# A change to a kernel

A Trainium2 kernel in raw Bass. Each change is traced through the code before it is run; then its result is given, and at the end why.

## The inputs

From the reference program:

~~~python
kernel_name = 'mk_gps_d2_gnn_r8_07d691'
~~~

The reference program's inputs, by name, type and shape:

~~~text
x: float32 [2000, 256]
src: int32 [64000]
dst: int32 [64000]
edge_attr_128: float32 [64000, 128]
edge_attr_16: float32 [64000, 16]
edge_attr_4: float32 [64000, 4]
edge_weight: float32 [64000]
L0_gnn_w1: float32 [256, 64]
L0_gnn_b1: float32 [64]
L0_gnn_kw1: float32 [128, 32]
L0_gnn_kb1: float32 [32]
L0_gnn_kw2: float32 [32, 4160]
L0_gnn_kb2: float32 [4160]
L0_gnn_w2: float32 [64, 256]
L0_gnn_b2: float32 [256]
L0_gnn_g_in: float32 [256]
L0_gnn_be_in: float32 [256]
L0_gnn_m_in: float32 [256]
L0_gnn_v_in: float32 [256]
L0_gnn_g_msg: float32 [64]
L0_gnn_be_msg: float32 [64]
L0_gnn_m_msg: float32 [64]
L0_gnn_v_msg: float32 [64]
L0_gnn_g_upd: float32 [64]
L0_gnn_be_upd: float32 [64]
L0_gnn_m_upd: float32 [64]
L0_gnn_v_upd: float32 [64]
L0_gnn_g_out: float32 [256]
L0_gnn_be_out: float32 [256]
L0_gnn_m_out: float32 [256]
L0_gnn_v_out: float32 [256]
L0_mix_w_qkv: float32 [256, 768]
L0_mix_b_qkv: float32 [768]
L0_mix_kln_g: float32 [32]
L0_mix_kln_b: float32 [32]
L0_mix_vln_g: float32 [32]
L0_mix_vln_b: float32 [32]
L0_mix_w1: float32 [256, 256]
L0_mix_b1: float32 [256]
L0_mix_w2: float32 [256, 256]
L0_mix_b2: float32 [256]
L0_ffn_weight: float32 [256, 256]
L0_ffn_bias: float32 [256]
L1_gnn_W_up0: float32 [64, 64]
L1_gnn_W_up1: float32 [64, 64]
L1_gnn_M1: float32 [16, 64]
L1_gnn_M2: float32 [64, 64]
L1_gnn_M3: float32 [64, 64]
L1_gnn_M4: float32 [64, 256]
L1_gnn_W_lin0: float32 [64, 64]
L1_gnn_W_lin1: float32 [64, 64]
L1_gnn_Wsc0: float32 [64, 64]
L1_gnn_Wsc1: float32 [64, 64]
L1_gnn_Wc0: float32 [64, 5]
L1_gnn_Wc1: float32 [64, 4]
L1_gnn_WB0: float32 [64, 64]
L1_gnn_WB1: float32 [64, 64]
L1_gnn_gamma0: float32 [64]
L1_gnn_beta0: float32 [64]
L1_gnn_gamma1: float32 [64]
L1_mix_Wqkv: float32 [1536, 256]
L1_mix_Wout: float32 [256, 512]
L1_mix_bout: float32 [256]
L1_ffn_attention_mask: float32 [8, 1, 1, 512]
L1_ffn_wr: float32 [256, 1]
L1_ffn_br: float32 [1]
L1_ffn_w1: float32 [256, 1024]
L1_ffn_b1: float32 [1024]
L1_ffn_w2: float32 [1024, 256]
L1_ffn_b2: float32 [256]
~~~

## The kernel

This version passes the check below. Parts that the changes do not touch are left out, as marked.

~~~python
from contextlib import ExitStack
import concourse.bass as bass
from concourse import mybir
F32 = mybir.dt.float32
I32 = mybir.dt.int32
F32R = mybir.dt.float32r
BF16 = mybir.dt.bfloat16
ALU = mybir.AluOpType
ACT = mybir.ActivationFunctionType
AX = mybir.AxisListType
P = 128
N, D, E = 2000, 256, 64000
NT = (N + P - 1) // P
NPAD = NT * P
LAST = N - (NT - 1) * P
ET = E // P
WIN = 8
NW = N + WIN
H = 64
KH = 32
GR = 5
QT = ET // 4
QB = 5
NB = QT // QB
XT_ = QT + 2
CH = H + 1 + KH
MIX0 = 4
LEAD = 8
AAT = MIX0 + 4 * NT + 6
H1AT = [AAT + 4 + 2 * i for i in range(8)]
MOAT = [H1AT[-1] + 2 + 3 * i for i in range(8)]
ETP = 512
ROUND = 24
ROUNDS = -(-ET // ROUND)
QR = ROUND // 4
NQ = ROUNDS * QR
NO = NQ // 2
MLPS = 3 * NO + 4
RBS = ROUNDS + 1
OCT = 8 * P
NSLOT = 3
NCH = 500
EPS = 1e-5
SMALL = 1720
NA = 5
ARENA = 32256
RING = 7744
SEL = N // 2 - 1
class Area:
    def __init__(self, tensor, start, end):
        self.tensor, self.at, self.end = tensor, start, end
    def take(self, n):
        a = self.at
        self.at += n
        assert self.at <= self.end, (self.at, self.end)
        return self.tensor[:, a:a + n]
def build(nc, A, out):
    ctx = ExitStack()
    with ctx:
        def sb(name, cols, dt=F32, parts=P):
            return ctx.enter_context(nc.sbuf_tensor(name, [parts, cols], dt))
        def sem(name):
            return ctx.enter_context(nc.semaphore(name))
        arena = sb("arena", ARENA)
        ring = sb("ring", RING)
        XT = sb("XT", 2 * NPAD)[:, :].rearrange("p (k n) -> p k n", k=2)
# ... lines 67 to 69 left out
        LO = sb("LO", ET)
# ... lines 71 to 75 left out
        npassI = sb("npassI", 2, I32, 1)
        W2S = sb("W2S", 16 * H)[:, :].rearrange("p (q j) -> p q j", q=16)
        wfT = sb("wfT", 512)[:, :].rearrange("p (k c) -> p k c", k=2)
        ps = ctx.enter_context(nc.psum_tensor("ps", [P, 8, 512], F32))
        sm = Area(small, 0, SMALL)
        ident = sm.take(P)
# ... lines 82 to 87 left out
        bnv = sm.take(30).rearrange("p (v c) -> p v c", v=5)
        bns = sm.take(6)
        bnb = sm.take(6)
        bnt = sm.take(6)
        ones = sm.take(P)
        w1g = sm.take(2 * H).rearrange("p (k h) -> p k h", k=2)
# ... lines 94 to 118 left out
        def rows(off):
            return arena[:, off:off + NT * D].rearrange("p (t d) -> p t d", d=D)
        def cols(off, k=2):
            return arena[:, off:off + k * NPAD].rearrange("p (k n) -> p k n", k=k)
        YT = cols(0)
        ROW = rows(4096)
        YROW = rows(8192)
        LT = cols(12288)
        H1T = LT
        MO = cols(4096)
        MT = arena[0:H, 16384:16384 + NPAD]
        EA = arena[:, 8192:9728].rearrange("p (g e) -> p g e", g=3)
        KC = arena[:, 9728:11264].rearrange("p (b g c) -> p b g c", b=3, c=32)
        SQ = arena[:, 11264:11776]
        RT = arena[:, 11776:12032].rearrange("p (g e) -> p g e", g=2)
        AF = arena[:, 12032:12032 + 2 * CH].rearrange("p (g c) -> p g c", g=2)
        OU = arena[:, 18432:23552].rearrange("p (b q e) -> p b q e", b=2, q=16)
        RM = arena[:, 23552:25600].rearrange("p (b t q w) -> p b t q w", b=2, t=4, q=KH)
        MROW = arena[:, 26624:26624 + NT * H].rearrange("p (t h) -> p t h", h=H)
# ... lines 138 to 144 left out
        VS = a1.take(NT * 16)
        r0 = Area(ring, 0, RING)
        MR = r0.take(4 * 4 * CH).rearrange("p (g t c) -> p g t c", g=4, t=4)
        SW = r0.take(2 * 20 * 32).rearrange("p (b t w) -> p b t w", b=2, t=20)
        AFT = r0.take(2 * 160).rearrange("p (b e) -> p b e", b=2)
        UB = r0.take(2 * 160).rearrange("p (b e) -> p b e", b=2)
        U = arena[:, 18432:18432 + NPAD]
# ... lines 152 to 154 left out
        KVM = r0.take(2 * P).rearrange("p (g c) -> p g c", g=2)
        AM = r0.take(512).rearrange("p (g c) -> p g c", g=2)
        GM = r0.take(512).rearrange("p (g c) -> p g c", g=2)
# ... lines 158 to 161 left out
        span = sm.take(2)
# ... lines 163 to 171 left out
        UPR = rows(26752)
# ... lines 173 to 184 left out
        Q = a3.take(2 * 4 * 8 * H).rearrange("p (g s c) -> p g s c", g=2, s=4)
        EV = a3.take(2 * 9 * H).rearrange("p (g b c) -> p g b c", g=2, c=H)
        SS = a3.take(3 * 8 * 32).rearrange("p (o s k w) -> p o s k w", o=3, s=8, k=4)
        OH = a3.take(8 * WIN).rearrange("p (s w) -> p s w", s=8)
# ... lines 189 to 192 left out
        RBF = a3b.take(3 * OCT // 2).rearrange("p (g e) -> p g e", g=3)
        r3 = Area(ring, 0, 2432)
        shv = r3.take(ETP * 4).rearrange("p (t k) -> p t k", k=4)
        AR = arena[:, 18432:22528].rearrange("p (t b c) -> p t b c", b=4, c=64)
        BR = arena[:, 26752:30848].rearrange("p (t b c) -> p t b c", b=4, c=64)
        TMP = [arena[:, 22528 + 512 * i:23040 + 512 * i].rearrange("p (t c) -> p t c", c=64) for i in range(4)]
        BT = cols(12320)
        Y1 = cols(8192)
        OT = cols(18432)
        HT = cols(12320, 8)
        WB = arena[:, 28704:28704 + NPAD]
# ... lines 204 to 211 left out
        fb2 = r4.take(256)
        fw1 = ring[:, 0:2048].rearrange("p (k c) -> p k c", k=2)
        fw2 = r4.take(2048).rearrange("p (m c) -> p m c", m=8)
        OUTR = XT.rearrange("p k n -> p (k n)").rearrange("p (t d) -> p t d", d=D)
        junk = XT[:, 0, 0:N]
        mtab = nc.dram_tensor("mtab", [NPAD, H], F32, kind="Internal").ap()
        utab = nc.dram_tensor("utab", [NPAD, D], F32, kind="Internal").ap()
        lod = nc.dram_tensor("lod", [ET], F32, kind="Internal").ap()
        S = {n: sem(n) for n in (
            "s_zero", "s_idx", "s_const", "s_x", "s_w0", "s_lod", "s_lo", "s_npass", "s_dve", "s_span",
            "s_bnvar", "s_bnstd", "s_bn", "s_lt", "s_msg", "s_mt", "s_mtr", "s_mrow", "s_mtab",
            "s_wc", "s_kv", "s_kvc", "s_mx", "s_vstd", "s_kvt", "s_kvm", "s_A", "s_Am",
            "s_G", "s_Gm", "s_bv", "s_bvm", "s_h1", "s_h1e", "s_mm", "s_moe", "s_mo",
            "s_e", "s_relu", "s_tr", "s_rc", "s_mask", "s_seg", "s_oc", "s_aff", "s_ae", "s_con", "s_conc",
            "s_rmw", "s_step", "s_base",
            "s_u", "s_ue", "s_o0", "s_w1", "s_ff", "s_up", "s_upr", "s_utab", "s_w4", "s_fw1",
            "s_k1", "s_k1q", "s_v1", "s_v1q", "s_v1s", "s_v1std", "s_rk1", "s_v1n", "s_kvt1", "s_vnf",
            "s_kvm1", "s_A1", "s_Am1", "s_G1", "s_Gm1",
            "s_y1", "s_y1e", "s_acc1", "s_mlp", "s_silu", "s_tpw", "s_prod", "s_seg1", "s_ev", "s_turn", "s_rmw1", "s_oh",
            "s_ar", "s_are", "s_b", "s_bt", "s_bte", "s_o", "s_oe", "s_nr", "s_nre", "s_nvar", "s_nstd",
            "s_wb", "s_wbe", "s_wct", "s_wcol", "s_hh", "s_he", "s_yy", "s_out", "s_store", "s_base1")}
        lnr = [[sem(f"{w}{n}") for n in range(4)] for w in ("rowT", "row", "lnvar", "lnstd", "lny", "colT", "col", "xt")]
        rowT, row, lnvar, lnstd, lny, colT, col, xtd = lnr
        gath = [sem(f"gath{k}") for k in range(4)]
        eal = [sem(f"eal{k}") for k in range(3)]
        rbl = [sem(f"rbl{k}") for k in range(3)]
        g1l = [sem(f"g1l{k}") for k in range(NSLOT)]
        block = ctx.enter_context(nc.Block())
        NLOAD = {}
        def fills(n, of, slots):
            return len(range(n % slots, of, slots))
        turned = ps[:, 5, 0:32 * NA]
        pick = ident.rearrange("p (t k w) -> p k t w", t=4, k=4)
        def sums(t):
            return turned.rearrange("p (h w) -> p h w", h=NA)[:, :, WIN * t:WIN * t + WIN]
        def half_of(c):
            return slice(c % 2 * H, (c % 2 + 1) * H)
        def vload(eng):
            eng.wait_ge(S["s_npass"], 1)
            return eng.value_load(npassI[0:1, 0:1], min_val=1, max_val=N // WIN + 1)
        @block.sync
        def _(sp):
            def ld(dst, a, s):
                NLOAD[s] = NLOAD.get(s, 0) + 1
                return sp.dma_start(dst, a).then_inc(S[s], 16)
            ld(drI, A["dst_r"], "s_idx")
            ld(dstI, A["dst_l"], "s_idx")
            sp.wait_ge(S["s_zero"], 2)
            ld(ROW[:, 0:NT - 1, :], A["x"][0:(NT - 1) * P, :].rearrange("(t p) d -> p t d", p=P), "s_x")
            ld(ROW[0:LAST, NT - 1, :], A["x"][(NT - 1) * P:N, :], "s_x")
            ld(ident, A["ident"], "s_const")
            ld(iota8, A["iota8"], "s_const")
            ld(bnv.rearrange("p v c -> p (v c)"), A["bnv"], "s_const")
            ld(ones, A["ones"], "s_const")
            ld(src[:, :], A["src_l"], "s_const")
            ld(ewt[:, :], A["ew"], "s_const")
            ld(mask32, A["mask32"], "s_const")
            ld(w1g.rearrange("p k h -> p (k h)"), A["w1g"], "s_const")
            for d_, n_ in ((kw1, "kw1"), (kb1c, "kb1c"), (idd, "idd"), (w2g, "w2g"), (wV[0:CH, :], "wV"),
                           (bq, "bq"), (b1c, "b1c"), (b2c, "b2c"), (bfc, "bfc"), (boc, "boc"),
                           (l1v.rearrange("p v c -> p (v c)"), "l1v"), (brc, "brc"), (fb1, "fb1"), (wr, "wr"),
                           (bkvr, "bkvr"), (gkv, "gkv"), (bkv, "bkv"),
# ... lines 274 to 278 left out
            for k in range(2):
                ld(XT[:, k, 0:N], A["xT"][k * P:(k + 1) * P, :], "s_w0")
            sp.wait_ge(S["s_span"], 1)
            sp.dma_start(lod.rearrange("(p q) -> p q", q=4), lohi[0:125, 0:4]).then_inc(S["s_lod"], 16)
            sp.wait_ge(S["s_lod"], 16)
            sp.dma_start(LO[:, :], lod.rearrange("(a n) -> a n", a=1).broadcast_to([P, ET])).then_inc(S["s_lo"], 16)
            sp.wait_ge(S["s_mrow"], 2)
            sp.dma_start(mtab.rearrange("(t p) h -> p t h", p=P), MROW).then_inc(S["s_mtab"], 16)
            npass = vload(sp)
            sp.wait_ge(colT[0], 8)
            with sp.Fori(0, npass) as j:
                for n in range(QT):
                    sp.wait_ge(S["s_e"], j * QT + max(n - 3, -1) + 2)
                    sp.dma_start(EA[:, n % 3, :], A["eaT"][:, n * 512:(n + 1) * 512]).then_inc(eal[n % 3], 16)
                for k in range(3):
# ... lines 294 to 330 left out
        def _(pool):
            npass = vload(pool)
            pool.wait_ge(S["s_mtab"], 16)
            with pool.Fori(0, npass) as j:
                for n in range(QT):
                    pool.wait_ge(S["s_seg"], j * QT + max(n - 4, -1) + 2)
                    pool.sem_inc(S["s_step"], 1)
                    for k in range(4):
# ... lines 339 to 354 left out
        def _(act):
            def rows_and_std(v):
                if v:
                    for i in range(NT // 2):
                        act.wait_ge(rowT[v], i + 1)
                        act.activation(ROW[:, 2 * i:2 * i + 2, :].rearrange("p t d -> p (t d)"),
                                       ps[:, 4 + i % 4, :], ACT.Copy).then_inc(row[v], 1)
                act.wait_ge(lnvar[v], 1)
                act.activation(std, var, ACT.Sqrt).then_inc(lnstd[v], 1)
            def cols_out(v):
                for i in range(NT // 2):
                    c, k = divmod(i, 2)
                    act.wait_ge(colT[v], i + 1)
                    act.activation(YT[:, k, 512 * c:512 * c + 512], ps[:, i % 4, :], ACT.Copy).then_inc(col[v], 1)
            act.wait_ge(S["s_bnvar"], 1)
            act.activation(bns, bnt, ACT.Sqrt).then_inc(S["s_bnstd"], 1)
            rows_and_std(0)
            cols_out(0)
            act.wait_ge(col[0], 8)
            act.wait_ge(S["s_bn"], 1)
            for k in range(2):
                act.activation(LT[:, k, :], YT[:, k, :], ACT.Relu, bias=bnb[:, k:k + 1],
                               scale=bns[:, k:k + 1]).then_inc(S["s_lt"], 1)
            for c in range(4):
                act.wait_ge(S["s_msg"], c + 1)
                act.activation(MT[:, 512 * c:512 * c + 512], ps[0:H, c, :], ACT.Relu, bias=bnb[0:H, 2:3],
                               scale=bns[0:H, 2:3]).then_inc(S["s_mt"], 1)
            act.sem_inc(S["s_relu"], 1)
            act.sem_inc(S["s_rc"], 1)
            act.sem_inc(S["s_oc"], 1)
            act.sem_inc(S["s_ae"], 1)
            act.sem_inc(S["s_conc"], 1)
            act.wait_ge(S["s_w0"], 16 * NLOAD["s_w0"])
            npass = vload(act)
            def relu(j, n):
                act.wait_ge(S["s_e"], j * QT + n + 2)
                act.wait_ge(S["s_tr"], j * QT + max(n - 2, -1) + 2)
                act.activation(RT[:, n % 2, :], ps[:, 0, 0:P], ACT.Relu, bias=kb1c[:, 0:1]).then_inc(S["s_relu"], 1)
            def edges(j, n):
                act.wait_ge(S["s_tr"], j * QT + n + 2)
                act.wait_ge(S["s_seg"], j * QT + max(n - 4, -1) + 2)
                act.activation(MR[:, n % 4, :, H + 1:], ps[:, 1, 0:P].rearrange("p (t q) -> p t q", t=4),
                               ACT.Copy).then_inc(S["s_rc"], 1)
            def affine(j, n):
                act.wait_ge(S["s_aff"], j * XT_ + n + 2)
                ins = None
                if n < QT:
                    ins = act.activation(AF[:, n % 2, :], ps[:, 4, 0:CH], ACT.Copy)
                if n >= 2:
                    b, k = divmod(n - 2, QB)
                    if k == 0:
                        act.wait_ge(S["s_con"], j * NB + max(b - 2, -1) + 2)
                    ins = act.activation(AFT[0:CH, b % 2, 32 * k:32 * k + 32].rearrange("p (t w) -> p t w", t=4),
                                         ps[0:CH, 4, P:2 * P].rearrange("p (t w) -> p t w", t=4)[:, :, 0:WIN], ACT.Copy)
                ins.then_inc(S["s_ae"], 1)
            def outer(j, n):
                b, k = divmod(n, QB)
                act.wait_ge(S["s_seg"], j * QT + n + 2)
                if k == 0:
                    act.wait_ge(S["s_con"], j * NB + max(b - 2, -1) + 2)
                act.activation(OU[:, b % 2, :, 32 * k:32 * k + 32].rearrange("p q (t w) -> p q t w", t=4),
                               ps[:, 2 + n % 2, :].rearrange("p (t q w) -> p q t w", t=4, q=16),
                               ACT.Copy).then_inc(S["s_oc"], 1)
            def contracted(j, b):
                act.wait_ge(S["s_con"], j * NB + b + 2)
                act.wait_ge(S["s_rmw"], (j * NB + max(b - 2, -1) + 1) * 20 + 1)
                act.activation(UB[:, b % 2, :], ps[:, 5, 0:160], ACT.Copy).then_inc(S["s_conc"], 1)
            def mix(j, n):
                t, k = divmod(n - MIX0, 4)
# ... lines 424 to 434 left out
                if n in H1AT:
# ... lines 436 to 440 left out
                    act.activation(H1T[:, o, 512 * c:512 * c + 512], ps[:, 6 + i % 2, :], ACT.Gelu,
                                   bias=bvec[:, o:o + 1]).then_inc(S["s_h1e"], 1)
                if n in MOAT:
                    i = MOAT.index(n)
                    c, o = divmod(i, 2)
                    act.wait_ge(S["s_mm"], j * 8 + i + 1)
                    act.activation(MO[:, o, 512 * c:512 * c + 512], ps[:, 6 + i % 2, :], ACT.Identity,
                                   bias=b2c[:, o:o + 1]).then_inc(S["s_moe"], 1)
            with act.Fori(0, npass) as j:
                for n in range(-3, QT + 7):
# ... lines 451 to 473 left out
            def silu(j, o, layer_):
                act.wait_ge(S["s_mlp"], j * MLPS + 3 * o + layer_ + 10)
                act.activation((R1, R2, R3)[layer_].rearrange("p (b e) -> p b e", b=2), ps[:, 0:2, 0:256],
                               ACT.Silu).then_inc(S["s_silu"], 1)
            def collect(j, n, par):
                act.wait_ge(S["s_seg1"], j * NQ + n + 3)
                act.wait_ge(S["s_turn"], j * (NQ + 1) + n + 1)
                sg = ps[:, 4, :].rearrange("p (b c) -> p b c", c=H)
                act.activation(EV[:, par, 0:4, :], sg[:, 0:4, :], ACT.Copy)
                act.activation(EV[:, par, 4:9:2, :], sg[:, 5:8, :], ACT.Copy)
                act.activation(EV[:, par, 5:8:2, :], sg[:, 4:5, :].broadcast_to([P, 2, H]), ACT.Copy).then_inc(S["s_ev"], 1)
            def squares(u):
                for h in range(8):
                    q = act.activation(SQ1[:, 64 * h:64 * h + 64], ps[:, 6, 64 * h:64 * h + 64], ACT.Square,
                                       accum_out=VS1[:, u, h:h + 1])
                return q
# ... lines 490 to 534 left out
            for i in range(NT // 2):
                act.wait_ge(S["s_ar"], i + 1)
                act.activation(AR[:, 2 * i:2 * i + 2, :, :].rearrange("p t b c -> p (t b c)"), ps[:, 4 + i % 4, :],
                               ACT.Copy).then_inc(S["s_are"], 1)
            def back(i):
                c, k = divmod(i, 2)
                act.wait_ge(S["s_bt"], i + 1)
                act.activation(BT[:, k, 512 * c:512 * c + 512], ps[:, i % 4, :], ACT.Copy).then_inc(S["s_bte"], 1)
            for i in range(4):
                back(i)
            for i in range(8):
                c, o = divmod(i, 2)
                act.wait_ge(S["s_y1"], i + 1)
                act.activation(Y1[:, o, 512 * c:512 * c + 512], ps[:, 4 + i % 4, :], ACT.Identity,
                               bias=boc[:, o:o + 1]).then_inc(S["s_y1e"], 1)
            for i in range(4, 8):
                back(i)
            for i in range(8):
                c, k = divmod(i, 2)
                act.wait_ge(S["s_o"], i + 1)
                act.activation(OT[:, k, 512 * c:512 * c + 512], ps[:, 4 + i % 4, :], ACT.Copy).then_inc(S["s_oe"], 1)
            act.wait_ge(S["s_nvar"], 1)
            act.activation(nrm, nrm, ACT.Sqrt).then_inc(S["s_nstd"], 1)
            rows_and_std(3)
            cols_out(3)
            for c in range(4):
                act.wait_ge(S["s_wb"], c + 1)
                act.activation(WB[:, 512 * c:512 * c + 512], ps[:, 4 + c, :], ACT.Identity,
                               bias=brc[:, 0:1]).then_inc(S["s_wbe"], 1)
            for i in range(32):
                c, m = divmod(i, 8)
                act.wait_ge(S["s_hh"], i + 1)
                act.activation(HT[:, m, 512 * c:512 * c + 512], ps[:, i % 4, :], ACT.Gelu_apprx_tanh,
                               bias=fb1[:, m:m + 1]).then_inc(S["s_he"], 1)
        @block.tensor
        def _(pe):
            def to_rows(v):
                pe.wait_ge(xtd[v], 1)
                for i in range(NT // 2):
                    if v == 3:
                        pe.wait_ge(xtd[v], i // 2 + 1)
                    if i >= 4:
                        pe.wait_ge(row[v], i - 3)
                    for t in range(2):
                        for k in range(2):
                            tr = pe.transpose(ps[:, 4 + i % 4, t * D + k * P:t * D + (k + 1) * P],
                                              XT[:, k, (2 * i + t) * P:(2 * i + t + 1) * P], ident)
                    tr.then_inc(rowT[v], 1)
            def to_cols(v):
                for i in range(NT // 2):
                    c, k = divmod(i, 2)
                    pe.wait_ge(lny[v], 4 * c + 4)
                    if i >= 4:
                        pe.wait_ge(col[v], i - 3)
                    for t in range(4):
                        tr = pe.transpose(ps[:, i % 4, t * P:(t + 1) * P], YROW[:, 4 * c + t, k * P:(k + 1) * P], ident)
                    tr.then_inc(colT[v], 1)
            pe.wait_ge(S["s_const"], 16 * NLOAD["s_const"])
            pe.wait_ge(S["s_idx"], 32)
            pe.wait_ge(S["s_span"], 1)
            pe.transpose(ps[0:1, 7, 0:125], span[0:125, 0:1], ident[0:125, 0:125]).then_inc(S["s_span"], 1)
            to_cols(0)
            for c in range(4):
                pe.wait_ge(S["s_lt"], 2)
                for k in range(2):
                    mm = pe.matmul(ps[0:H, c, :], w1g[:, k, :], LT[:, k, 512 * c:512 * c + 512],
                                   start=(k == 0), stop=(k == 1))
                mm.then_inc(S["s_msg"], 1)
            for i in range(2):
                pe.wait_ge(S["s_mt"], 2 * i + 2)
                for t in range(8):
                    n = 8 * i + t
                    tr = pe.transpose(ps[:, 4 + i, t * H:(t + 1) * H], MT[:, n * P:(n + 1) * P], ident[0:H, 0:H])
                tr.then_inc(S["s_mtr"], 1)
            pe.wait_ge(S["s_w0"], 16 * NLOAD["s_w0"])
            pe.wait_ge(S["s_mrow"], 2)
            pe.sem_inc(S["s_e"], 1)
            pe.sem_inc(S["s_tr"], 1)
            pe.sem_inc(S["s_seg"], 1)
            pe.sem_inc(S["s_aff"], 1)
            pe.sem_inc(S["s_con"], 1)
            npass = vload(pe)
            def edge_net(j, n):
                pe.wait_ge(eal[n % 3], (j * fills(n, QT, 3) + n // 3 + 1) * 16)
                pe.wait_ge(S["s_relu"], j * QT + n + 1)
                for t in range(4):
                    mm = pe.matmul(ps[32 * t:32 * t + 32, 0, 0:P], kw1, EA[:, n % 3, t * P:(t + 1) * P],
                                   start=True, stop=True)
                mm.then_inc(S["s_e"], 1)
            def edge_rows(j, n):
                pe.wait_ge(S["s_relu"], j * QT + n + 2)
                pe.wait_ge(S["s_rc"], j * QT + n + 1)
                pe.wait_ge(S["s_mask"], j * QT + n + 1)
                pe.transpose(ps[:, 1, 0:P], RT[:, n % 2, :], ident).then_inc(S["s_tr"], 1)
            def affine(j, n, part):
                if part == 0:
                    pe.wait_ge(S["s_ae"], j * XT_ + n + 1)
                    if n >= 2:
                        tr = pe.transpose(ps[0:CH, 4, P:2 * P], AF[:, n % 2, :], ident)
                        if n >= QT:
                            tr.then_inc(S["s_aff"], 1)
                elif n < QT:
                    pe.wait_ge(S["s_mask"], j * QT + n + 2)
# ... lines 638 to 642 left out
            def outer(j, n):
                pe.wait_ge(S["s_oc"], j * QT + max(n - 2, -1) + 2)
                for t in range(4):
                    for h in range(2):
                        mm = pe.matmul(ps[h * H:(h + 1) * H, 2 + n % 2, t * P:(t + 1) * P], MR[:, n % 4, t, 0:H],
                                       RM[:, n % 2, t, 16 * h:16 * h + 16, :].rearrange("p q w -> p (q w)"),
                                       start=True, stop=True)
                mm.then_inc(S["s_seg"], 1)
            def contract(j, b, part):
                if part == 0:
                    pe.wait_ge(S["s_oc"], j * QT + b * QB + QB + 1)
                    pe.wait_ge(S["s_ae"], j * XT_ + b * QB + QB + 3)
                    pe.wait_ge(S["s_conc"], j * NB + b + 1)
                    pe.matmul(ps[0:H, 5, 0:160], wV[0:CH, :], AFT[0:CH, b % 2, :], start=True, stop=False)
                for q in range(16)[(0, 6, 12)[part]:(6, 12, 16)[part]]:
                    mm = pe.matmul(ps[q % 2 * H:(q % 2 + 1) * H, 5, 0:160], W2S[:, q, :], OU[:, b % 2, q, :],
                                   start=(q == 1), stop=(q >= 14))
                if part == 2:
                    mm.then_inc(S["s_con"], 1)
# ... lines 662 to 796 left out
            def weights(j, n, quad, octet):
                pe.wait_ge(S["s_prod"], j * NQ + n + 3)
                if octet is not None:
                    pe.wait_ge(S["s_silu"], j * MLPS + 3 * octet + 3)
                for a in range(2):
                    c = (2 * quad + a) * P
                    for h in range(2):
                        hs = slice(h * H, (h + 1) * H)
                        mm = pe.matmul(ps[:, 2 + h, a * D:(a + 1) * D], R3[hs, c:c + P], m4[hs, :], start=True, stop=True)
                mm.then_inc(S["s_tpw"], 1)
            def segment(j, n, par, slot):
                pe.wait_ge(S["s_prod"], j * NQ + n + 4)
                pe.wait_ge(S["s_ev"], j * NQ + n + 2)
                for t in range(4):
                    mm = pe.matmul(ps[32 * t:32 * t + 32, 4, :],
                                   SS[:, slot // 2, slot % 2 * 4 + t, :, :].rearrange("p k w -> p (k w)"),
                                   Q[:, par, t, :], start=True, stop=True)
                mm.then_inc(S["s_seg1"], 1)
            def turn(j, n, par):
                pe.wait_ge(S["s_ev"], j * NQ + n + 3)
                pe.wait_ge(S["s_rmw1"], j * 4 * (NQ + 2) + 4 * (n + 2) + 1)
                for m, (b, k) in enumerate(((7, 3), (5, 2), (4, 1), (0, 0), (2, 0))):
                    tr = pe.matmul(turned[:, 32 * m:32 * m + 32], EV[:, par, b:b + 2, :].rearrange("p b c -> p (b c)"),
                                   pick[:, k, :, :], start=True, stop=True)
                tr.then_inc(S["s_turn"], 1)
# ... lines 822 to 887 left out
            def back(i):
                c, k = divmod(i, 2)
                pe.wait_ge(S["s_b"], c // 2 + 1)
                if i >= 4:
                    pe.wait_ge(S["s_bte"], i - 3)
                for t in range(4):
                    tr = pe.transpose(ps[:, i % 4, t * P:(t + 1) * P],
                                      BR[:, 4 * c + t, 2 * k:2 * k + 2, :].rearrange("p b c -> p (b c)"), ident)
                tr.then_inc(S["s_bt"], 1)
# ... lines 897 to 899 left out
            for i in range(8):
                c, o = divmod(i, 2)
                pe.wait_ge(S["s_are"], i + 5) if i < 4 else pe.wait_ge(S["s_y1e"], i - 3)
                for k in range(2):
                    mm = pe.matmul(ps[:, 4 + i % 4, :], GM1[:, k, o * P:(o + 1) * P], YT[:, k, 512 * c:512 * c + 512],
# ... lines 905 to 908 left out
            for i in range(8):
                c, k = divmod(i, 2)
                pe.wait_ge(S["s_bte"], i + 1)
                pe.wait_ge(S["s_oe"], i - 3) if i >= 4 else pe.wait_ge(S["s_y1e"], i + 5)
                pe.matmul(ps[:, 4 + i % 4, :], bdb[:, k, :], BT[:, k, 512 * c:512 * c + 512], start=True, stop=False)
                pe.matmul(ps[:, 4 + i % 4, :], bds[:, k, :], YT[:, k, 512 * c:512 * c + 512], start=False,
# ... lines 915 to 921 left out
            to_cols(3)
            pe.wait_ge(row[3], 8)
            pe.wait_ge(S["s_fw1"], 16)
            for c in range(4):
                pe.wait_ge(col[3], 2 * c + 2)
                for k in range(2):
                    mm = pe.matmul(ps[:, 4 + c, :], wrb[:, k, :], YT[:, k, 512 * c:512 * c + 512],
                                   start=(k == 0), stop=(k == 1))
                mm.then_inc(S["s_wb"], 1)
            for i in range(4):
                pe.wait_ge(S["s_wbe"], 4)
                for t in range(4):
                    tr = pe.transpose(ps[:, 4 + i, t * P:(t + 1) * P], WB[:, (4 * i + t) * P:(4 * i + t + 1) * P], ident)
                tr.then_inc(S["s_wct"], 1)
            for i in range(32):
                c, m = divmod(i, 8)
# ... lines 938 to 953 left out
        def _(dve):
            links = [0]
            def link(ins):
                links[0] += 1
                ins.then_inc(S["s_dve"], 1)
                dve.wait_ge(S["s_dve"], links[0])
            def layer_norm(v):
                for t in range(NT):
                    if v:
                        dve.wait_ge(row[v], t // 2 + 1)
                    ins = dve.bn_stats(st[:, t, :], ROW[:, t, :])
                link(ins)
                for t in range(NT):
                    ins = dve.bn_aggr(mv[:, t, :], st[:, t, :])
                link(ins)
                dve.tensor_scalar(var, mv[:, :, 1], EPS, None, ALU.add).then_inc(lnvar[v], 1)
                dve.wait_ge(lnstd[v], 1)
                link(dve.reciprocal(rs, std))
                for t in range(NT):
                    dve.tensor_scalar(YROW[:, t, :], ROW[:, t, :], mv[:, t, 0:1], rs[:, t:t + 1],
                                      ALU.subtract, ALU.mult).then_inc(lny[v], 1)
            dve.memset(ROW[:, NT - 1, :], 0.0).then_inc(S["s_zero"], 1)
            dve.memset(XT[:, :, N:NPAD], 0.0).then_inc(S["s_zero"], 1)
            dve.memset(vacc[:, :], 0.0)
            dve.memset(dloc[:, ET:], -1.0)
            dve.memset(baseI[:, :], 0)
            dve.wait_ge(S["s_idx"], 32)
            dve.tensor_copy(dstF[:, :], dstI)
            link(dve.tensor_copy(dr, drI))
            dve.memset(MR[:, :, :, H:H + 1], 1.0)
            dve.memset(SW, 0.0)
            drv = dr.rearrange("p (q e) -> p q e", q=4)
            dve.tensor_reduce(lohi[0:125, 0:4], drv, AX.X, ALU.min)
            link(dve.tensor_reduce(lohi[0:125, 4:8], drv, AX.X, ALU.max))
            link(dve.tensor_tensor(cnt3[0:125, 0, 0:4], lohi[0:125, 4:8], lohi[0:125, 0:4], ALU.subtract))
            dve.tensor_reduce(span[0:125, 0:1], cnt3[0:125, 0, 0:4], AX.X, ALU.max).then_inc(S["s_span"], 1)
            dve.wait_ge(S["s_span"], 2)
            link(dve.tensor_reduce(span[0:1, 1:2], ps[0:1, 7, 0:125], AX.X, ALU.max))
            link(dve.tensor_copy(npassI[0:1, 1:2], span[0:1, 1:2]))
            link(dve.tensor_scalar(npassI[0:1, 1:2], npassI[0:1, 1:2], 3, None, ALU.arith_shift_right))
            dve.tensor_scalar(npassI[0:1, 0:1], npassI[0:1, 1:2], 1, None, ALU.add).then_inc(S["s_npass"], 1)
            dve.wait_ge(S["s_const"], 16 * NLOAD["s_const"])
            dve.tensor_scalar(bnt, bnv[:, 3, :], EPS, None, ALU.add).then_inc(S["s_bnvar"], 1)
            dve.wait_ge(S["s_bnstd"], 1)
            link(dve.reciprocal(bns, bns))
            link(dve.tensor_tensor(bns, bns, bnv[:, 0, :], ALU.mult))
            link(dve.tensor_tensor(bnb, bnv[:, 4, :], bnv[:, 2, :], ALU.subtract))
            link(dve.tensor_tensor(bnb, bnb, bns, ALU.mult))
            dve.tensor_tensor(bnb, bnb, bnv[:, 1, :], ALU.add).then_inc(S["s_bn"], 1)
            dve.wait_ge(S["s_x"], 32)
            layer_norm(0)
            for i in range(2):
                dve.wait_ge(S["s_mtr"], i + 1)
                dve.tensor_copy(MROW[:, 8 * i:8 * i + 8, :].rearrange("p t h -> p (t h)"),
                                ps[:, 4 + i, :]).then_inc(S["s_mrow"], 1)
            def centre(w, g, c):
                wv = w.rearrange("p (g c) -> p g c", c=c)
                m = wmean[0:w.shape[0], 0:g]
                link(dve.tensor_reduce(m, wv, AX.X, ALU.add))
                link(dve.tensor_scalar(m, m, 1.0 / c, None, ALU.mult))
                link(dve.tensor_tensor(wv, wv, m.unsqueeze(2).broadcast_to([w.shape[0], g, c]), ALU.subtract))
            dve.wait_ge(S["s_w0"], 16 * NLOAD["s_w0"])
            for k in range(2):
                centre(wkv[:, k, :], 16, 32)
# ... lines 1018 to 1020 left out
            for k in range(2):
                link(dve.scalar_tensor_tensor(XT[:, k, :], YT[:, k, :], bnb[:, 4 + k:5 + k], XT[:, k, :], ALU.add, ALU.add))
            dve.wait_ge(S["s_lo"], 16)
            link(dve.tensor_copy(base[:, :], LO[:, :]))
            npass = vload(dve)
            regs = [dve.alloc_register(name=f"start{k}") for k in range(GR)]
            def window_starts(t, n):
                dve.load(regs[0:n], baseI[0:1, bass.ds(LEAD + t, n)])
                return [dve.snap(x, min_val=0, max_val=N) for x in regs[0:n]]
            def windows(done):
                dve.tensor_tensor(dloc[:, 0:ET], dstF[:, :], base[:, :], ALU.subtract)
                dve.tensor_copy(baseI[:, LEAD:LEAD + ET], base[0:1, :]).then_inc(S["s_oh"], 1)
                dve.wait_ge(S["s_oh"], done)
            def next_windows(done):
                dve.tensor_scalar(base[:, :], base[:, :], float(WIN), float(N), ALU.add,
                                  ALU.min).then_inc(S["s_oh"], 1)
                dve.wait_ge(S["s_oh"], done)
            dve.sem_inc(S["s_rmw"], 1)
            dve.sem_inc(S["s_mask"], 1)
            with dve.Fori(0, npass) as j:
                per = 2 + 2 * NB
                windows(j * per + 1)
                def select(b):
                    c = j * per + 1 + 2 * b
                    o = SW[:, b % 2, :, 0:WIN]
                    dve.tensor_tensor(o, iota8.unsqueeze(1).broadcast_to([P, 20, WIN]),
                                      dloc[:, 20 * b:20 * b + 20].unsqueeze(2).broadcast_to([P, 20, WIN]),
                                      ALU.is_equal).then_inc(S["s_oh"], 1)
                    dve.wait_ge(S["s_oh"], c + 1)
                    dve.tensor_tensor(o, o, ewt[:, 20 * b:20 * b + 20].unsqueeze(2).broadcast_to([P, 20, WIN]),
                                      ALU.mult).then_inc(S["s_oh"], 1)
                    dve.wait_ge(S["s_oh"], c + 2)
                def masks(n):
                    b, k = divmod(n, QB)
                    dve.wait_ge(S["s_rc"], j * QT + n + 2)
                    dve.wait_ge(S["s_seg"], j * QT + max(n - 2, -1) + 2)
                    dve.tensor_tensor(RM[:, n % 2, :, :, :],
                                      ps[:, 1, 0:P].rearrange("p (t q) -> p t q", t=4).unsqueeze(3).broadcast_to([P, 4, KH, WIN]),
                                      SW[:, b % 2, 4 * k:4 * k + 4, 0:WIN].unsqueeze(2).broadcast_to([P, 4, KH, WIN]),
                                      ALU.mult).then_inc(S["s_mask"], 1)
                def add(b, k, first):
                    if k == 0:
                        dve.wait_ge(S["s_conc"], j * NB + b + 2)
                    v = vacc[:, bass.ds(first[k % 4], WIN)]
                    dve.wait_ge(S["s_rmw"], (j * NB + b) * 20 + k + 1)
                    dve.tensor_tensor(v, v, UB[:, b % 2, WIN * k:WIN * k + WIN], ALU.add).then_inc(S["s_rmw"], 1)
                def mix(n):
# ... lines 1068 to 1072 left out
                    if 0 <= t < NT and k == 1:
                        dve.wait_ge(S["s_kvc"], j * NT + t + 1)
                        dve.tensor_reduce(vs, SQ.rearrange("p (g c) -> p g c", c=32), AX.X, ALU.add).then_inc(S["s_mx"], 1)
                        dve.wait_ge(S["s_mx"], c + 1)
                        dve.tensor_scalar(vs, vs, 1.0 / 32, EPS, ALU.mult, ALU.add).then_inc(S["s_mx"], 1)
# ... lines 1078 to 1151 left out
                def select(t0, o, slot, step):
                    c = b0 + j * per + 1 + 2 * o
                    if step == 0:
                        dve.tensor_tensor(OH, iota8.unsqueeze(1).broadcast_to([P, 8, WIN]),
                                          dloc[:, bass.ds(t0, 8)].unsqueeze(2).broadcast_to([P, 8, WIN]),
                                          ALU.is_equal).then_inc(S["s_oh"], 1)
                    else:
                        dve.wait_ge(S["s_oh"], c + 1)
                        dve.tensor_tensor(SS[:, slot, :, :, :], OH.unsqueeze(2).broadcast_to([P, 8, 4, WIN]),
                                          shv[:, bass.ds(t0, 8), :].unsqueeze(3).broadcast_to([P, 8, 4, WIN]),
                                          ALU.mult).then_inc(S["s_oh"], 1)
                def add1(n, t, first):
                    if t == 0:
                        dve.wait_ge(S["s_turn"], j * (NQ + 1) + n + 3)
                    a = acc1[:, :, bass.ds(first[t], WIN)]
                    dve.wait_ge(S["s_rmw1"], j * 4 * (NQ + 2) + 4 * (n + 2) + t + 1)
                    dve.tensor_tensor(a, a, sums(t), ALU.add).then_inc(S["s_rmw1"], 1)
                def products(par, slot, part):
                    tp = ps[:, 2:4, :].rearrange("p h (a b c) -> p (h a) b c", a=2, b=4)
                    x = G1[:, slot, :, :].rearrange("p s (b c) -> p s b c", b=4)
                    q = Q[:, par, :, :].rearrange("p s (b c) -> p s b c", b=8)
                    if part == 0:
                        return dve.tensor_tensor(q[:, :, 0:5:4, :], tp[:, :, 0:2, :],
                                                 x[:, :, 0:1, :].broadcast_to([P, 4, 2, H]), ALU.mult)
                    return dve.tensor_tensor(q[:, :, 4 * part - 3:4 * part, :],
                                             tp[:, :, part + 1:part + 2, :].broadcast_to([P, 4, 3, H]), x[:, :, 1:4, :],
                                             ALU.mult)
# ... lines 1179 to 1217 left out
            def W(v):
                return wc[:, v, :].unsqueeze(1).broadcast_to([P, NT // 2, 64])
            def tt(o, a, b, op):
                link(dve.tensor_tensor(o, a, b, op))
            for h in range(2):
                A_ = AR[:, h * NT // 2:(h + 1) * NT // 2, :, :]
                B_ = BR[:, h * NT // 2:(h + 1) * NT // 2, :, :]
# ... lines 1225 to 1313 left out
def kernel(**inputs):
# ... lines 1315 to 1317 left out
    I = {k: np.asarray(v) for k, v in inputs.items()}
    perm = np.concatenate([np.arange(64)] + [64 + 3 * np.arange(64) + x for x in range(3)])
    def kt(a):
        k = a.shape[0] // 128
        return np.ascontiguousarray(a.reshape(k, 128, -1).transpose(1, 0, 2).reshape(128, -1))
    def colv(v):
        return np.ascontiguousarray(v.reshape(-1, 128).T)
    def twice(v):
        return np.concatenate([v, v])
    def blocks(parts):
        a = np.zeros((128, 2, 128), np.float32)
        for n, b in enumerate(parts):
            r = 64 * (n % 2)
            a[r:r + 64, n // 2, r:r + 64] = b
        return a.reshape(128, 256)
    A = {}
# ... lines 1334 to 1347 left out
    A["iota8"] = np.tile(np.arange(WIN, dtype=np.float32), (128, 1))
# ... lines 1349 to 1370 left out
    A["kb1c"] = np.tile(g("kb1"), 4)[:, None]
    A["idd"] = np.tile(np.eye(H, dtype=np.float32), (2, 1))
    A["w2g"] = np.tile(g("w2")[:, perm], (2, 1))
# ... lines 1374 to 1384 left out
    A["gkv"] = np.tile(np.concatenate([np.tile(m("kln_g"), 8), np.tile(m("vln_g"), 8)]), (128, 1))
    A["bkv"] = np.tile(np.concatenate([np.tile(m("kln_b"), 8), np.tile(m("vln_b"), 8)]), (128, 1))
# ... lines 1387 to 1397 left out
    def two(w):
        a = np.zeros((128, 128), np.float32)
        a[:w.shape[0], :64] = w
        a[64:64 + w.shape[0], :64] = w
        return a
    A["m1"], A["m2"], A["m3"] = two(g1("M1")), two(g1("M2")), two(g1("M3"))
    A["m4"] = np.tile(g1("M4"), (2, 1))
# ... lines 1405 to 1411 left out
    A["wc"] = np.tile(np.concatenate([g1("Wc0").T.reshape(-1), g1("Wc1").T.reshape(-1)]), (128, 1))
# ... lines 1413 to 1423 left out
    A["brc"] = np.tile(f("br"), (128, 1))
# ... lines 1425 to 1427 left out
    A["fb2"] = np.tile(f("b2")[perm], (128, 1))
    nc = _bacc.Bacc("TRN2", target_bir_lowering=False, num_devices=1)
    arrays, aps = {}, {}
    for name, a in A.items():
# ... lines 1432 to 1434 left out
        aps[name] = nc.dram_tensor("in_" + name, a.shape, mybir.dt.from_np(a.dtype), kind="ExternalInput").ap()
    out = nc.dram_tensor("out_0", (N, D), F32, kind="ExternalOutput").ap()
# ... lines 1437 to 1442 left out
~~~

## The check

Each version is built for the chip and then run in the instruction-level simulator with its race detector on. The run must end, and the outputs must be finite and agree with the reference within bounds. A version can fail by a data race, a semaphore race, a deadlock, NaN or inf, wrong values, a read of memory that it has not written, or a refusal by the build. The simulator fills memory that was never written with NaN and refuses most reads of bytes that still belong to an earlier tile. The race detector takes semaphore waits and drains, with what follows from them, as order. Queue order serves between TensorE's matmuls and transposes, except in the row-tile case below; on another engine it does not order a compute instruction's write after an earlier compute instruction's read, whatever the distance. It also counts as data races, when nothing orders them, two engines on one PSUM bank and 32-partition quadrant, reads included; two matmuls from different row tiles of one tiling mode into one bank and quadrant; and two Pool instructions in which different Q7 cores both read or both write the same 16 partitions, the cores being counted from each operand's start partition. A wait on an engine's compute instruction covers its earlier compute instructions. Most reads of SBUF or PSUM bytes last written under another tensor's name are refused, padding included.

## Change 1, to the kernel above

~~~diff
--- before.py
+++ after.py
@@ -218,7 +218,7 @@
         utab = nc.dram_tensor("utab", [NPAD, D], F32, kind="Internal").ap()
         lod = nc.dram_tensor("lod", [ET], F32, kind="Internal").ap()
         S = {n: sem(n) for n in (
-            "s_zero", "s_idx", "s_const", "s_x", "s_w0", "s_lod", "s_lo", "s_npass", "s_dve", "s_span",
+            "s_zero", "s_idx", "s_bnl", "s_const", "s_x0", "s_x1", "s_x2", "s_w0", "s_lod", "s_lo", "s_npass", "s_dve", "s_span",
             "s_bnvar", "s_bnstd", "s_bn", "s_lt", "s_msg", "s_mt", "s_mtr", "s_mrow", "s_mtab",
             "s_wc", "s_kv", "s_kvc", "s_mx", "s_vstd", "s_kvt", "s_kvm", "s_A", "s_Am",
             "s_G", "s_Gm", "s_bv", "s_bvm", "s_h1", "s_h1e", "s_mm", "s_moe", "s_mo",
@@ -230,7 +230,8 @@
             "s_y1", "s_y1e", "s_acc1", "s_mlp", "s_silu", "s_tpw", "s_prod", "s_seg1", "s_ev", "s_turn", "s_rmw1", "s_oh",
             "s_ar", "s_are", "s_b", "s_bt", "s_bte", "s_o", "s_oe", "s_nr", "s_nre", "s_nvar", "s_nstd",
             "s_wb", "s_wbe", "s_wct", "s_wcol", "s_hh", "s_he", "s_yy", "s_out", "s_store", "s_base1")}
-        lnr = [[sem(f"{w}{n}") for n in range(4)] for w in ("rowT", "row", "lnvar", "lnstd", "lny", "colT", "col", "xt")]
+        lnr = [[sem(f"{w}{n}") if n or w not in ("rowT", "row", "xt") else None for n in range(4)]
+               for w in ("rowT", "row", "lnvar", "lnstd", "lny", "colT", "col", "xt")]
         rowT, row, lnvar, lnstd, lny, colT, col, xtd = lnr
         gath = [sem(f"gath{k}") for k in range(4)]
         eal = [sem(f"eal{k}") for k in range(3)]
@@ -256,12 +257,14 @@
                 return sp.dma_start(dst, a).then_inc(S[s], 16)
             ld(drI, A["dst_r"], "s_idx")
             ld(dstI, A["dst_l"], "s_idx")
-            sp.wait_ge(S["s_zero"], 2)
-            ld(ROW[:, 0:NT - 1, :], A["x"][0:(NT - 1) * P, :].rearrange("(t p) d -> p t d", p=P), "s_x")
-            ld(ROW[0:LAST, NT - 1, :], A["x"][(NT - 1) * P:N, :], "s_x")
+            sp.wait_ge(S["s_zero"], 1)
+            for c, (a, b) in enumerate(((0, 4), (4, 8), (8, NT - 1))):
+                ld(ROW[:, a:b, :], A["x"][a * P:b * P, :].rearrange("(t p) d -> p t d", p=P), f"s_x{c}")
+            ld(ROW[0:LAST, NT - 1, :], A["x"][(NT - 1) * P:N, :], "s_x2")
+            ld(bnv.rearrange("p v c -> p (v c)"), A["bnv"], "s_bnl")
             ld(ident, A["ident"], "s_const")
             ld(iota8, A["iota8"], "s_const")
-            ld(bnv.rearrange("p v c -> p (v c)"), A["bnv"], "s_const")
+            sp.wait_ge(S["s_zero"], 2)
             ld(ones, A["ones"], "s_const")
             ld(src[:, :], A["src_l"], "s_const")
             ld(ewt[:, :], A["ew"], "s_const")
@@ -369,16 +372,22 @@
             act.wait_ge(S["s_bnvar"], 1)
             act.activation(bns, bnt, ACT.Sqrt).then_inc(S["s_bnstd"], 1)
             rows_and_std(0)
-            cols_out(0)
-            act.wait_ge(col[0], 8)
             act.wait_ge(S["s_bn"], 1)
-            for k in range(2):
-                act.activation(LT[:, k, :], YT[:, k, :], ACT.Relu, bias=bnb[:, k:k + 1],
-                               scale=bns[:, k:k + 1]).then_inc(S["s_lt"], 1)
+            def message(c):
+                act.wait_ge(S["s_msg"], c + 1)
+                act.activation(MT[:, 512 * c:512 * c + 512], ps[0:H, 4 + c, :], ACT.Relu, bias=bnb[0:H, 2:3],
+                               scale=bns[0:H, 2:3]).then_inc(S["s_mt"], 1)
             for c in range(4):
-                act.wait_ge(S["s_msg"], c + 1)
-                act.activation(MT[:, 512 * c:512 * c + 512], ps[0:H, c, :], ACT.Relu, bias=bnb[0:H, 2:3],
-                               scale=bns[0:H, 2:3]).then_inc(S["s_mt"], 1)
+                for k in range(2):
+                    act.wait_ge(colT[0], 2 * c + k + 1)
+                    act.activation(YT[:, k, 512 * c:512 * c + 512], ps[:, 2 * c % 4 + k, :], ACT.Copy).then_inc(col[0], 1)
+                for k in range(2):
+                    act.wait_ge(col[0], 2 * c + k + 1)
+                    act.activation(LT[:, k, 512 * c:512 * c + 512], YT[:, k, 512 * c:512 * c + 512], ACT.Relu,
+                                   bias=bnb[:, k:k + 1], scale=bns[:, k:k + 1]).then_inc(S["s_lt"], 1)
+                if c:
+                    message(c - 1)
+            message(3)
             act.sem_inc(S["s_relu"], 1)
             act.sem_inc(S["s_rc"], 1)
             act.sem_inc(S["s_oc"], 1)
@@ -593,18 +602,30 @@
             pe.wait_ge(S["s_idx"], 32)
             pe.wait_ge(S["s_span"], 1)
             pe.transpose(ps[0:1, 7, 0:125], span[0:125, 0:1], ident[0:125, 0:125]).then_inc(S["s_span"], 1)
-            to_cols(0)
-            for c in range(4):
-                pe.wait_ge(S["s_lt"], 2)
+            def message(c):
+                pe.wait_ge(S["s_lt"], 2 * c + 2)
                 for k in range(2):
-                    mm = pe.matmul(ps[0:H, c, :], w1g[:, k, :], LT[:, k, 512 * c:512 * c + 512],
+                    mm = pe.matmul(ps[0:H, 4 + c, :], w1g[:, k, :], LT[:, k, 512 * c:512 * c + 512],
                                    start=(k == 0), stop=(k == 1))
                 mm.then_inc(S["s_msg"], 1)
+            for c in range(4):
+                for k in range(2):
+                    pe.wait_ge(lny[0], 4 * c + 4)
+                    if c >= 2:
+                        pe.wait_ge(col[0], 2 * c + k - 3)
+                    for t in range(4):
+                        tr = pe.transpose(ps[:, 2 * c % 4 + k, t * P:(t + 1) * P], YROW[:, 4 * c + t, k * P:(k + 1) * P],
+                                          ident)
+                    tr.then_inc(colT[0], 1)
+                if c:
+                    message(c - 1)
+            pe.wait_ge(S["s_npass"], 1)
+            message(3)
             for i in range(2):
                 pe.wait_ge(S["s_mt"], 2 * i + 2)
                 for t in range(8):
                     n = 8 * i + t
-                    tr = pe.transpose(ps[:, 4 + i, t * H:(t + 1) * H], MT[:, n * P:(n + 1) * P], ident[0:H, 0:H])
+                    tr = pe.transpose(ps[:, i, t * H:(t + 1) * H], MT[:, n * P:(n + 1) * P], ident[0:H, 0:H])
                 tr.then_inc(S["s_mtr"], 1)
             pe.wait_ge(S["s_w0"], 16 * NLOAD["s_w0"])
             pe.wait_ge(S["s_mrow"], 2)
@@ -961,6 +982,8 @@
                 for t in range(NT):
                     if v:
                         dve.wait_ge(row[v], t // 2 + 1)
+                    elif t in (0, 4, 8):
+                        dve.wait_ge(S[f"s_x{t // 4}"], 16 * NLOAD[f"s_x{t // 4}"])
                     ins = dve.bn_stats(st[:, t, :], ROW[:, t, :])
                 link(ins)
                 for t in range(NT):
@@ -987,12 +1010,7 @@
             link(dve.tensor_reduce(lohi[0:125, 4:8], drv, AX.X, ALU.max))
             link(dve.tensor_tensor(cnt3[0:125, 0, 0:4], lohi[0:125, 4:8], lohi[0:125, 0:4], ALU.subtract))
             dve.tensor_reduce(span[0:125, 0:1], cnt3[0:125, 0, 0:4], AX.X, ALU.max).then_inc(S["s_span"], 1)
-            dve.wait_ge(S["s_span"], 2)
-            link(dve.tensor_reduce(span[0:1, 1:2], ps[0:1, 7, 0:125], AX.X, ALU.max))
-            link(dve.tensor_copy(npassI[0:1, 1:2], span[0:1, 1:2]))
-            link(dve.tensor_scalar(npassI[0:1, 1:2], npassI[0:1, 1:2], 3, None, ALU.arith_shift_right))
-            dve.tensor_scalar(npassI[0:1, 0:1], npassI[0:1, 1:2], 1, None, ALU.add).then_inc(S["s_npass"], 1)
-            dve.wait_ge(S["s_const"], 16 * NLOAD["s_const"])
+            dve.wait_ge(S["s_bnl"], 16)
             dve.tensor_scalar(bnt, bnv[:, 3, :], EPS, None, ALU.add).then_inc(S["s_bnvar"], 1)
             dve.wait_ge(S["s_bnstd"], 1)
             link(dve.reciprocal(bns, bns))
@@ -1000,12 +1018,16 @@
             link(dve.tensor_tensor(bnb, bnv[:, 4, :], bnv[:, 2, :], ALU.subtract))
             link(dve.tensor_tensor(bnb, bnb, bns, ALU.mult))
             dve.tensor_tensor(bnb, bnb, bnv[:, 1, :], ALU.add).then_inc(S["s_bn"], 1)
-            dve.wait_ge(S["s_x"], 32)
             layer_norm(0)
+            dve.wait_ge(S["s_span"], 2)
+            link(dve.tensor_reduce(span[0:1, 1:2], ps[0:1, 7, 0:125], AX.X, ALU.max))
+            link(dve.tensor_copy(npassI[0:1, 1:2], span[0:1, 1:2]))
+            link(dve.tensor_scalar(npassI[0:1, 1:2], npassI[0:1, 1:2], 3, None, ALU.arith_shift_right))
+            dve.tensor_scalar(npassI[0:1, 0:1], npassI[0:1, 1:2], 1, None, ALU.add).then_inc(S["s_npass"], 1)
             for i in range(2):
                 dve.wait_ge(S["s_mtr"], i + 1)
                 dve.tensor_copy(MROW[:, 8 * i:8 * i + 8, :].rearrange("p t h -> p (t h)"),
-                                ps[:, 4 + i, :]).then_inc(S["s_mrow"], 1)
+                                ps[:, i, :]).then_inc(S["s_mrow"], 1)
             def centre(w, g, c):
                 wv = w.rearrange("p (g c) -> p g c", c=c)
                 m = wmean[0:w.shape[0], 0:g]
~~~

### Trace

**Step 1. The hunks in order.**
- Semaphores: `s_x` becomes `s_x0`, `s_x1`, `s_x2`, and `s_bnl` is new.
- `lnr`: entry 0 of `rowT`, `row` and `xt` becomes None.
- SP: waits `s_zero` >= 1, loads `x` in three chunks plus the tail, puts `bnv` on `s_bnl`, and waits `s_zero` >= 2 later.
- ACT: merges the YT copies, the LT relu and the message relu per chunk c. Messages are read from banks 4+c.
- PE: the same interleave, with a wait on `s_npass` before `message(3)`. MT transposes go to banks 0 and 1.
- `layer_norm(0)`: per-chunk waits.
- DVE: the span/npass block moves behind `layer_norm(0)`, and the `s_const` and `s_x` waits go.
- MROW is copied from banks 0 and 1.

**Step 2. Semaphore count and names.** +4 (`s_bnl`, `s_x0`, `s_x1`, `s_x2`), -1 (`s_x`), -3 (the None entries) gives 0, so the total is what the earlier version held. Could a None be used? `to_rows(v)` uses `xtd[v]` and `rowT[v]`, but the printed head of PE does not call it. `rows_and_std(0)` and `layer_norm(0)` touch `rowT`/`row` only `if v`. The left-out lines cannot be checked for an index 0. No printed line has one.

**Step 3. Loads of x.** The first DVE instruction is `dve.memset(ROW[:, NT - 1, :], 0.0)` with +1, and the XT memset follows with +1. Value 1 is therefore the ROW memset, in queue completion order (the Trainium skill's PSUM page calls the VectorE queue strict FIFO). The tail load of 80 rows into tile 15 comes after `s_zero` >= 1. Chunks are tiles 0-3, 4-7 and 8-14. `s_x0` and `s_x1` get 16 each, and `s_x2` gets 32 from two DMAs. `layer_norm` waits 16 at t=0, 16 at t=4 and 32 at t=8. Could 32 be met before both land? No, 32 is the full sum of both, which meets the rule on the skill's DMA page. XT is loaded later, behind `s_zero` >= 2.

**Step 4. The `s_const` wait removed from DVE.** `bnv` is read first by `tensor_scalar(bnt, bnv[:, 3, :]...)`, after `dve.wait_ge(S["s_bnl"], 16)` with a single load. Who orders `iota8` and `ewt` on DVE? After `layer_norm(0)` comes `dve.wait_ge(S["s_span"], 2)`. The second increment is PE's transpose, issued after `pe.wait_ge(S["s_const"], 16 * NLOAD["s_const"])`. NLOAD is filled in the sync block, which is traced earlier, so dropping `bnv` lowers the count by itself. Pool's `src` is ordered through `s_mtab`, then `s_mrow`, then DVE. Closed by the `s_span` wait.

**Step 5. BN and norm handshake.** DVE: `s_bnvar`, wait `s_bnstd`, linked ops, `s_bn`, then `layer_norm(0)`: `lnvar`, wait `lnstd`. ACT: wait `s_bnvar`, Sqrt, wait `lnvar`, Sqrt, wait `s_bn`. The orders agree. Nothing in this stretch waits on PE.

**Step 6. Transposes against ACT copies.** `2 * c % 4 + k` gives banks 0,1 / 2,3 / 0,1 / 2,3 on both engines. At c=2 PE waits `col[0]` >= 1 for k=0 and 2 for k=1, the copies out of banks 0 and 1. At c=3 it waits 3 and 4, for banks 2 and 3. ACT waits `colT[0]` >= 2c+k+1, the exact transpose. The relu reads YT after `act.wait_ge(col[0], 2 * c + k + 1)`, which covers ACT's own write. The last such wait is 8, replacing the removed one.

**Step 7. Is there a cycle?** PE: T0, T1, M0, T2, M1, T3, M2, npass, M3. ACT: C0 L0, C1 L1 m0, C2 L2 m1, C3 L3 m2, m3. M0 needs `s_lt` 2 (L0). m0 needs M0, which needs T1, free of ACT. T2 needs `col` 1 and 2 (C0). M1 needs `s_lt` 4 (L1, before m0). C2 needs T2, before M1. T3 needs C1. M2 needs `s_lt` 6 (L2, before m1), and M3 needs 8 (L3, before m2). The `s_npass` increment on DVE follows `layer_norm(0)` and PE's early span transpose. No cycle.

**Step 8. Bank 7.** PE writes `ps[0:1, 7, 0:125]` early, and DVE now reduces it late. `message(3)` writes `ps[0:H, 7, :]`, the same quadrant. Can they overlap? PE first takes `pe.wait_ge(S["s_npass"], 1)`. That increment stands on the DVE op after the linked reduce. Messages 0 to 2 write banks 4 to 6, and DVE touches none of these. Closed.

**Step 9. Banks 0 and 1 for MT.** i=0 waits `s_mt` >= 2, raised by m1 after C2, so the copies of banks 0 and 1 are over. i=1 waits 4, covering all message reads of banks 4 to 7. Eight transposes of 64 columns fill 512 columns. DVE reads bank i after `s_mtr` i+1 while PE writes at most the other bank. PE then waits `s_mrow` 2 before edge work on banks 0 and 1.

**Step 10. Banks 4 and 5 are no longer written on all partitions. Does a later read meet bytes never written?** ACT reads `ps[:, 4, 0:CH]` after `s_aff`. The matmuls that fill it are partly left out (affine), so that cannot be settled in full. The AFT part reads `ps[0:CH, 4, P:2 * P]`, written by the printed transpose for n>=2, and ACT reads it only for n>=2. `ps[:, 5, 0:160]` has rows 0-63 from wV and even q, and 64-127 from odd q, with `start=(q == 1)`. These groups write all they read. Banks 6 and 7 were not prefilled by the old head, apart from one row.

**Step 11. Arena reuse.** SP loads EA over YROW after `colT[0]` >= 8, still raised by the last transpose. ACT writes RT and AF over YROW after waiting `colT[0]` 8. LT (12288-16384) and MT (16384-18432) do not overlap. DVE's XT update reads YT after `s_mtr` 2, which follows `s_mt` 4 and so all YT copies. `bns` and `bnb` have no later printed writer.

**Step 12. Weighing.** Every moved access has an ordering line, and operands keep legal engines and dtypes. The riskiest new access is `message(3)` into bank 7 against the delayed DVE reduce, closed by the `s_npass` wait. What remains open is a hidden use of `row[0]`, `xtd[0]` or `s_x`, and the left-out affine lines. The forecast is a pass.

Verdict before the run: it passes the check (chance of passing: 88 in 100).

### Result

The version passed the check. It also gave the right result on a Trainium2 chip.

## Why change 1 passed

A near version failed with a data race:

~~~text
PsumBankConflict: PSUM bank conflict (core 0): PE WRITE(ps) and the earlier DVE READ(ps) both use PSUM bank 7, partitions 0-31, and nothing orders them: the earlier instruction is DVE instruction #70 and engine PE is only synchronized with DVE instructions through #69.
Prior Instruction I-21184 : DVE TensorReduce wait:S[s_span]>=2 out=[dt.float32@small_set+1243:[[1720, 1], [1, 1]]] in=[dt.float32@ps_set+3584:[[4096, 1], [1, 125]]] op=AluOpType.max axis=AxisListType.X  update:S[s_dve]++1
[cut]
~~~

From that version to this one (the hunks that bear on the fault; 4 others are left out):

~~~diff
--- before.py
+++ after.py
@@ -620,4 +620,5 @@
                 if c:
                     message(c - 1)
+            pe.wait_ge(S["s_npass"], 1)
             message(3)
             for i in range(2):
~~~

The weakest place is PSUM bank 7. PE's early span transpose fills `ps[0:1, 7, 0:125]`. The change moves DVE's `tensor_reduce` of that row behind `layer_norm(0)`, while `message(3)` now writes `ps[0:H, 4 + c, :]` with c = 3: bank 7, partitions 0-63. Both use the quadrant of partitions 0-31.

The only thing that orders them is `pe.wait_ge(S["s_npass"], 1)` before `message(3)`. DVE raises `s_npass` on its last npass operation, after the reduce has been linked through `s_dve`, so the read is complete.

The near version lacks that wait. Its message names the pair: PE WRITE(ps) against the TensorReduce over `[1, 125]` in bank 7, DVE instruction #70, with PE synchronized only through #69. Instruction #69 is likely the last YROW write, which PE had covered through `lny[0]` >= 16. `s_lt` adds only ACT's progress, and ACT waits on nothing from that reduce.

The rule is in the message and in the Trainium skill's PSUM page: two engines may not use one bank and quadrant at once, whichever bytes they touch. Before the change the head put messages in banks 0-3 and MT transposes in banks 4 and 5, so nothing in it wrote bank 7 after the span transpose. This version passed in the simulator and, separately, gave the right result on the chip.

The trace in hindsight. Step 8 decided it: it put the late reduce and `message(3)` in bank 7 and closed the pair with the `s_npass` wait, the line whose absence failed in the near version.

Step 7 is false in "T1, free of ACT". The second chunk's transposes wait `lny[0]` >= 8, and DVE raises `lny[0]` only after ACT's Sqrt raises `lnstd[0]`. That Sqrt stands before ACT's first copy, so the absence of a cycle holds.

The doubts in steps 2 and 12 about hidden uses of `row[0]`, `xtd[0]` or `s_x` are settled, since the version was built and ran. Step 10 rested partly on left-out affine lines; the simulator pass shows no refused read there.

To carry over. When a change delays one engine's read of a PSUM bank or moves another engine's output into new banks, list every bank and 32-partition quadrant with a pending read, and find the semaphore wait by which the next writer covers the reading instruction itself, not just the one before it.
